# A change to a kernel

A Trainium2 kernel in Tile. Each change is traced through the code before it is run; then its result is given, and at the end why.

## The inputs

From the reference program:

~~~python
kernel_name = 'mk_seq_postln_d2_jaxref_r4_35d30b'
~~~

The reference program's inputs, by name, type and shape:

~~~text
L0_attn_hidden_states: float32 [2, 1024, 512]
L0_attn_W_in: float32 [512, 2096]
L0_attn_conv_w: float32 [1056, 4]
L0_attn_conv_b: float32 [1056]
L0_attn_A_log: float32 [16]
L0_attn_D_skip: float32 [16]
L0_attn_dt_bias: float32 [16]
L0_attn_norm_w: float32 [1024]
L0_attn_W_out: float32 [1024, 512]
L0_ffn_weight: float32 [512, 512]
L0_ffn_scale: float32 [512]
L1_attn_w_y: float32 [512, 512]
L1_attn_b_y: float32 [512]
L1_attn_w_x: float32 [512, 512]
L1_attn_b_x: float32 [512]
L1_attn_conv_w: float32 [4, 512]
L1_attn_conv_b: float32 [512]
L1_attn_a_param: float32 [512]
L1_attn_w_ig: float32 [512, 512]
L1_attn_b_ig: float32 [512]
L1_attn_w_ag: float32 [512, 512]
L1_attn_b_ag: float32 [512]
L1_attn_w_out: float32 [512, 512]
L1_attn_b_out: float32 [512]
L1_ffn_gate_w: int32 [2048, 512]
L1_ffn_gate_scale: float32 [2048]
L1_ffn_up_w: int32 [2048, 512]
L1_ffn_up_scale: float32 [2048]
L1_ffn_down_w: int32 [512, 2048]
L1_ffn_down_scale: float32 [512]
~~~

## The kernel

This version passes the check below.

~~~python
import itertools
from contextlib import ExitStack
import concourse.bass as bass
import concourse.tile as tile
from concourse import mybir
from concourse.masks import make_identity
from concourse._compat import with_exitstack
F32 = mybir.dt.float32
F32R = mybir.dt.float32r
I32 = mybir.dt.int32
AF = mybir.ActivationFunctionType
ALU = mybir.AluOpType
PSUM = bass.MemoryType.PSUM
P = 128
TB = 512
NJ = TB // P
D = 512
NK = D // P
DI = 1024
NX = DI // P
NS = 16
NH = 16
HD = 64
FF = 2048
NF = FF // P
LN_EPS = 1e-5
LOG_FLOOR = -1.0e4
EXP_MAX = 88.72283
@with_exitstack
def model_kernel(ctx: ExitStack, tc: tile.TileContext, t: dict, out: bass.AP):
    nc = tc.nc
    ctx.enter_context(nc.allow_non_contiguous_dma(reason="small parameter columns"))
    BATCH, SEQ, _ = t["L0_attn_hidden_states"].shape
    NBLK = BATCH * SEQ // TB
    BPS = SEQ // TB
    xin = t["L0_attn_hidden_states"].rearrange("b (k j p) d -> (b k) p j d", p=P, j=NJ)
    xout = out.rearrange("b (k j p) d -> (b k) p j d", p=P, j=NJ)
    x_mid = tc.dram_tile([NBLK, P, NJ, D], F32, name="x_mid")
    cp = ctx.enter_context(tc.tile_pool(name="const", bufs=1))
    sp = ctx.enter_context(tc.tile_pool(name="small", bufs=2))
    ps = ctx.enter_context(tc.tile_pool(name="ps", bufs=8, space=PSUM))
    def bank(name):
        return ps.tile([P, 512], F32, tag="mm", name=name)
    first_layer, before_last = ExitStack(), ExitStack()
    op = first_layer.enter_context(tc.tile_pool(name="outer", bufs=1, side="right"))
    mp = before_last.enter_context(tc.tile_pool(name="mamba", bufs=1))
    IN_DIM = t["L0_attn_W_in"].shape[1]
    w_in = mp.tile([P, NK, IN_DIM], F32, tag="w_in", name="w_in")
    L = mp.tile([P, NH, TB], F32, tag="L", name="L")
    def tokens():
        return op.tile([P, NJ, D], F32, tag="x", name="x", bufs=3)
    X = [tokens() for _ in range(3)]
    w_in_src = t["L0_attn_W_in"].rearrange("(k p) c -> p k c", p=P)
    nc.sync.dma_start(X[0][:, 0:2], xin[0][:, 0:2])
    nc.scalar.dma_start(w_in[:, :, 2 * DI : IN_DIM], w_in_src[:, :, 2 * DI : IN_DIM])
    nc.sync.dma_start(X[0][:, 2:NJ], xin[0][:, 2:NJ])
    nc.sync.dma_start(w_in[:, :, DI : 2 * DI], w_in_src[:, :, DI : 2 * DI])
    def column(name, n, pool=cp, dma=nc.scalar):
        c = pool.tile([P, n], F32, tag=name, name=name)
        dma.dma_start(c, t[name].rearrange("(m p) -> p m", p=P))
        return c
    def row(name, n, pool=cp, dma=nc.scalar, tag=None):
        r = pool.tile([P, n], F32, tag=tag or name, name=name)
        dma.dma_start(r, t[name].partition_broadcast(P))
        return r
    dtb = row("L0_attn_dt_bias", NH)
    alog = row("L0_attn_A_log", NH)
    cw_src, cb_src = t["L0_attn_conv_w"], t["L0_attn_conv_b"]
    NBC = 2 * NS
    cwr = cp.tile([NBC, 4], F32, tag="cwr", name="cwr")
    nc.scalar.dma_start(cwr, cw_src[DI : DI + NBC])
    cbr = cp.tile([NBC, 1], F32, tag="cbr", name="cbr")
    nc.scalar.dma_start(cbr, cb_src[DI : DI + NBC].rearrange("(p o) -> p o", o=1))
    nc.sync.dma_start(w_in[:, :, 0:DI], w_in_src[:, :, 0:DI])
    taps = L[:NX, 0, :].rearrange("m (p k) -> m p k", k=4)
    nc.scalar.dma_start(taps, cw_src[0:DI].rearrange("(m p) k -> m p k", p=P))
    vecs = L[: 2 * NX, 1, :P]
    nc.scalar.dma_start(vecs[0:NX], cb_src[0:DI].rearrange("(m p) -> m p", p=P))
    nc.scalar.dma_start(vecs[NX:], t["L0_attn_norm_w"].rearrange("(m p) -> m p", p=P))
    skips = row("L0_attn_D_skip", NH)
    nc.sync.dma_start(X[1], xin[1])
    w_out = op.tile([P, NX, D], F32, tag="w_out", name="w_out")
    nc.sync.dma_start(w_out, t["L0_attn_W_out"].rearrange("(m p) o -> p m o", p=P))
    nc.sync.dma_start(X[2], xin[2])
    ident = cp.tile([P, P], F32, tag="ident", name="ident")
    make_identity(nc, ident)
    ones = cp.tile([P, 1], F32, tag="ones", name="ones")
    nc.gpsimd.memset(ones, 1.0)
    eps = cp.tile([P, 1], F32, tag="eps", name="eps")
    nc.gpsimd.memset(eps, LN_EPS)
    id4 = cp.tile([P, NJ, P], mybir.dt.bfloat16, tag="id4", name="id4")
    nc.vector.tensor_copy(id4, ident.unsqueeze(1).to_broadcast([P, NJ, P]))
    NR = 48
    pick = cp.tile([NR, NH], F32R, tag="pick", name="pick")
    nc.vector.tensor_tensor(pick, ident[:NR, 0:NH], ident[:NR, 32 : 32 + NH], ALU.add)
    pickn = cp.tile([NR, NH, NS], F32R, tag="pickn", name="pickn")
    nc.vector.tensor_copy(
        pickn, pick.bitcast(F32).unsqueeze(2).to_broadcast([NR, NH, NS])
    )
    pickc = cp.tile([NBC, 8, NS], F32, tag="pickc", name="pickc")
    nc.vector.tensor_copy(pickc, ident[:NBC, NS:NBC].unsqueeze(1).to_broadcast([NBC, 8, NS]))
    same = cp.tile([P, 2, HD], F32, tag="same", name="same")
    nc.vector.tensor_reduce(
        same[:, :, 0:1], ident.rearrange("p (r hh n) -> p hh r n", r=4, hh=2),
        axis=mybir.AxisListType.XY, op=ALU.add,
    )
    nc.vector.tensor_copy(same[:, :, 1:HD], same[:, :, 0:1].to_broadcast([P, 2, HD - 1]))
    def columns_of_layer():
        pw = bank("pw")
        for k in range(4):
            nc.tensor.transpose(
                pw[:, k * NX : (k + 1) * NX], taps[:, :, k : k + 1].rearrange("m p o -> m (p o)"),
                ident[:NX, :NX],
            )
        nc.tensor.transpose(pw[:, 4 * NX : 6 * NX], vecs, ident[: 2 * NX, : 2 * NX])
        cols = cp.tile([P, 6, NX], F32, tag="cols", name="cols")
        nc.scalar.copy(cols, pw[:, : 6 * NX].rearrange("p (a m) -> p a m", m=NX))
        dskip = cp.tile([P, NX], F32, tag="dskip", name="dskip")
        for hh in range(2):
            nc.gpsimd.tensor_copy(
                dskip[hh * HD : (hh + 1) * HD, :],
                skips[hh * HD : (hh + 1) * HD].rearrange("p (m two) -> p two m", two=2)[:, hh],
            )
        cwx = cols[:, 0:4, :].rearrange("p k m -> p m k")
        return cwx, cols[:, 4, :], cols[:, 5, :], dskip
    early = bank("early")
    for _ in range(14):
        nc.tensor.matmul(early[:, :P], ident, ident, start=True, stop=True)
    def exponents():
        endless = cp.tile([P, NH], F32, tag="endless", name="endless")
        nc.vector.tensor_scalar(endless, alog, EXP_MAX, LOG_FLOOR, ALU.is_gt, ALU.mult)
        rootA = cp.tile([P, NH], F32, tag="rootA", name="rootA")
        nc.vector.tensor_scalar(rootA, alog, EXP_MAX, None, ALU.is_le)
        nc.vector.tensor_tensor(rootA, rootA, alog, ALU.mult)
        nc.scalar.activation(rootA, rootA, AF.Exp, scale=0.5)
        rootN = cp.tile([P, NH], F32, tag="rootN", name="rootN")
        nc.vector.tensor_scalar(rootN, rootA, -1.0, None, ALU.mult)
        return endless, rootA, rootN
    def softplus(o, z, n):
        def tmp(k):
            return sp.tile([P, n], F32, tag=f"sp{k}", name=f"sp{k}", bufs=1)
        e, r, s, s2, p = (tmp(k) for k in range(5))
        nc.vector.scalar_tensor_tensor(e, z, -1.0, z, ALU.mult, ALU.min)
        nc.scalar.activation(e, e, AF.Exp)
        nc.vector.tensor_scalar(r, e, 2.0, None, ALU.add)
        nc.vector.reciprocal(r, r)
        nc.vector.tensor_tensor(s, e, r, ALU.mult)
        nc.vector.tensor_tensor(s2, s, s, ALU.mult)
        nc.vector.tensor_scalar(p, s2, 1.0 / 15.0, None, ALU.mult)
        for d in (13, 11, 9, 7, 5, 3):
            nc.vector.scalar_tensor_tensor(p, p, 1.0 / d, s2, ALU.add, ALU.mult)
        nc.vector.scalar_tensor_tensor(p, p, 1.0, s, ALU.add, ALU.mult)
        nc.vector.tensor_scalar(r, z, 0.0, None, ALU.max)
        nc.vector.scalar_tensor_tensor(o, p, 2.0, r, ALU.mult, ALU.add)
    def transposed(pool, b, X, tags=("xT",), split=False, bufs=1, by_act=False):
        pieces = [
            pool.tile([P, NK, TB], F32R if split else F32, tag=tag, name=f"{tag}{b}", bufs=bufs)
            for tag in tags
        ]
        xT = pieces[0]
        for k in range(NK):
            pt = bank("pt")
            for j in range(NJ):
                nc.tensor.transpose(
                    pt[:, j * P : (j + 1) * P], X[b][:, j, k * P : (k + 1) * P], ident
                )
            if split:
                nc.scalar.copy(xT[:, k, :], pt)
                nc.vector.tensor_tensor(
                    pieces[1][:, k, :], pt, xT[:, k, :].bitcast(F32), ALU.subtract
                )
            elif k % 2 or by_act:
                nc.scalar.copy(xT[:, k, :], pt)
            else:
                nc.vector.tensor_copy(xT[:, k, :], pt)
        return pieces
    def layernorm(x, n=NJ, engine=nc.vector):
        mv = sp.tile([P, NJ, 2], F32, tag="mv", name="mv")
        for j in range(n):
            st = sp.tile([P, 6], F32, tag="st", name="st", bufs=4)
            nc.vector.bn_stats(st, x[:, j, :])
            nc.vector.bn_aggr(mv[:, j, :], st)
        rs = sp.tile([P, NJ, 1], F32, tag="rs", name="rs")
        nc.scalar.activation(rs[:, :n], mv[:, :n, 1:2], AF.Sqrt, bias=eps)
        nc.vector.reciprocal(rs[:, :n], rs[:, :n])
        for j in range(n):
            engine.tensor_scalar(
                x[:, j, :], x[:, j, :], mv[:, j, 0:1], rs[:, j, :], ALU.subtract, ALU.mult
            )
    def causal_conv(acc, xpad, w):
        for k in range(3):
            nc.vector.scalar_tensor_tensor(
                acc, xpad[:, k : k + TB], w[:, k : k + 1], acc, ALU.mult, ALU.add
            )
    def weave(main, fill, plan, rest=True):
        for i, _ in enumerate(main):
            for _ in range(plan[i] if i < len(plan) else 0):
                next(fill, None)
        for _ in fill if rest else ():
            pass
    def alternate(a, b):
        for step in a:
            yield step
            yield next(a, None)
            yield next(b, None)
        yield from b
    carry = mp.tile([P, NX + 1, 3], F32, tag="carry", name="carry")
    a2 = mp.tile([P, NJ, NR], F32, tag="a2", name="a2")
    nc.vector.memset(a2, 0.0)
    zeros = mp.tile([P, 1], F32, tag="zeros", name="zeros")
    nc.vector.memset(zeros, 0.0)
    def tmp(name):
        return mp.tile([P, TB], F32, tag="tmp", name=name, bufs=6)
    def convolved(pm, n, b, row, w, bias, dst, xpad):
        started(pm, n, b, row, w, bias, dst, xpad)()
    def started(pm, n, b, row, w, bias, dst, xpad):
        if b % BPS == 0:
            nc.gpsimd.memset(xpad[:n, 0:3], 0.0)
        else:
            nc.gpsimd.tensor_copy(xpad[:n, 0:3], carry[:n, row, :])
        acc = tmp("acc")
        nc.scalar.activation(acc[:n, :], pm[:n, :], AF.Identity, bias=bias, scale=w[:, 3:4])
        if b % BPS < BPS - 1:
            nc.gpsimd.tensor_copy(carry[:n, row, :], xpad[:n, TB : TB + 3])
        def rest():
            causal_conv(acc[:n, :], xpad[:n, :], w)
            nc.scalar.activation(dst, acc[:n, :], AF.Silu)
        return rest
    def in_proj(xT, lo, n, name):
        pm = bank(name)
        for k in range(NK):
            nc.tensor.matmul(
                pm[:n, :], w_in[:, k, lo : lo + n], xT[:, k, :],
                start=(k == 0), stop=(k == NK - 1),
            )
        return pm
    def pieces(x):
        r = mp.tile([NR, TB], F32R, tag="rows", name="rows", bufs=2)
        nc.scalar.copy(r, x)
        nc.vector.tensor_tensor(r[32:NR], x[32:NR], r[32:NR].bitcast(F32), ALU.subtract)
        return r
    def head(b, st):
        if b >= 3:
            X.append(tokens())
            nc.sync.dma_start(X[b], xin[b])
        xT = st["xT"] = transposed(mp, b, X, bufs=2, by_act=b > 0)[0]
        pm = bank("pbc")
        half = TB // 2
        for k in range(NK):
            for i in range(2):
                nc.tensor.matmul(
                    pm[i * 64 : i * 64 + NR, :half], w_in[:, k, 2 * DI : IN_DIM],
                    xT[:, k, i * half : (i + 1) * half], start=(k == 0), stop=(k == NK - 1),
                )
        rows = mp.tile([P, 3 + TB], F32, tag="xpad", name="rpad", bufs=3)
        for i in range(2):
            nc.scalar.copy(
                rows[:NR, 3 + i * half : 3 + (i + 1) * half], pm[i * 64 : i * 64 + NR, :half]
            )
        BC = st["BC"] = mp.tile([NBC, TB], F32, tag="BC", name="BC")
        def mix():
            convolved(rows[:, 3:], NBC, b, NX, cwr, cbr, BC, rows)
        if b:
            mix()
        yield
        z = sp.tile([P, NJ, NH], F32, tag="z", name="z")
        dt = st["dt"] = sp.tile([P, NJ, NH], F32, tag="dt", name="dt")
        a = sp.tile([P, NJ, NH], F32, tag="a", name="a")
        pdt = bank("pdt")
        for j in range(NJ):
            nc.tensor.transpose(
                pdt[:, j * NH : (j + 1) * NH], rows[32:NR, 3 + j * P : 3 + (j + 1) * P],
                ident[32:NR, 32:NR],
            )
        nc.vector.tensor_tensor(
            z, pdt[:, : NJ * NH].rearrange("p (j h) -> p j h", h=NH),
            dtb.unsqueeze(1).to_broadcast([P, NJ, NH]), ALU.add,
        )
        softplus(dt.rearrange("p j h -> p (j h)"), z.rearrange("p j h -> p (j h)"), NJ * NH)
        nc.vector.tensor_tensor(a, dt, rootA.unsqueeze(1).to_broadcast([P, NJ, NH]), ALU.mult)
        nc.vector.scalar_tensor_tensor(
            a, a, 1.0e18, rootN.unsqueeze(1).to_broadcast([P, NJ, NH]), ALU.min, ALU.mult
        )
        nc.vector.tensor_tensor(a, a, endless.unsqueeze(1).to_broadcast([P, NJ, NH]), ALU.min)
        for lo in (0, 32):
            nc.vector.tensor_scalar(a2[:, :, lo : lo + NH], a, LOG_FLOOR, None, ALU.max)
        yield
        pa = bank("pa")
        for j in range(NJ):
            nc.tensor.transpose(pa[:NR, j * P : (j + 1) * P], a2[:, j, :], ident)
        dA, cum = tmp("dA")[:NR], tmp("cum")[:NR]
        r = st["r"] = mp.tile([NR, TB], F32R, tag="rows", name="rows", bufs=2)
        nc.scalar.activation(dA, pa[:NR, :], AF.Exp)
        nc.scalar.copy(r, dA)
        if b == 0:
            yield
        nc.vector.tensor_tensor(r[32:NR], dA[32:NR], r[32:NR].bitcast(F32), ALU.subtract)
        nc.vector.memset(r.bitcast(F32).rearrange("r (j t) -> r j t", t=P)[:, :, 0:1], 0.0)
        if b == 0:
            mix()
            yield
        for j in range(NJ):
            w = slice(j * P, (j + 1) * P)
            nc.vector.tensor_tensor_scan(
                cum[:, w], dA[:, w], zeros[:NR].to_broadcast([NR, P]), 1.0, ALU.mult, ALU.add
            )
        st["rc"] = pieces(cum)
        yield
    def parts(b, st):
        xT, BC = st["xT"], st["BC"]
        xc = st["xc"] = op.tile([P, NX, TB], F32, tag="xc", name="xc", bufs=2)
        def inner(m):
            px = in_proj(xT, DI + m * P, P, "px")
            xpad = mp.tile([P, 3 + TB], F32, tag="xpad", name="xpad", bufs=3)
            nc.scalar.copy(xpad[:, 3:], px)
            return started(px, P, b, m, cwx[:, m, :], cbx[:, m : m + 1], xc[:, m, :], xpad)
        def crows():
            pc = bank("pc")
            nc.tensor.matmul(pc, pickc.rearrange("r h n -> r (h n)"), BC, start=True, stop=True)
            st["CT"] = tmp("CT")
            nc.scalar.copy(st["CT"], pc)
        def grams():
            pgm = bank("pgm")
            pbt = bank("pbt")
            for j in range(NJ):
                s = slice(j * P, (j + 1) * P)
                nc.tensor.matmul(pgm[:, s], BC[:NS, s], st["CT"][:NS, s], start=True, stop=True)
                nc.tensor.transpose(pbt[:, j * NS : (j + 1) * NS], BC[:NS, s], ident[:NS, :NS])
            st["gm"] = mp.tile([P, TB], F32, tag="gm", name="gm")
            nc.scalar.copy(st["gm"], pgm)
            st["bt"] = sp.tile([P, NJ, NS], F32, tag="bt", name="bt", bufs=1)
            nc.vector.tensor_copy(
                st["bt"], pbt[:, : NJ * NS].rearrange("p (j n) -> p j n", n=NS)
            )
        def spans():
            cdec = st["cdec"] = mp.tile([P, 2, TB], F32, tag="cdec", name="cdec")
            over = st["over"] = sp.tile([P, 2, NJ], F32, tag="over", name="over")
            for q in range(2):
                pe = bank("pe")
                nc.tensor.matmul(
                    pe, pickn[:, 8 * q : 8 * q + 8, :].rearrange("r h n -> r (h n)"), st["rc"],
                    start=True, stop=True,
                )
                nc.vector.tensor_tensor(cdec[:, q, :], pe, st["CT"], ALU.mult)
                nc.vector.tensor_copy(
                    over[:, q, :].unsqueeze(2),
                    pe.rearrange("p (j t) -> p j t", t=P)[:, :, P - 1 : P],
                )
        def scans(h0):
            for h in range(h0, h0 + 4):
                pl = bank("pl")
                nc.tensor.matmul(
                    pl, pick[:, h : h + 1].to_broadcast([NR, P]), st["r"], start=True, stop=True
                )
                nc.vector.tensor_tensor_scan(
                    L[:, h, :], pl, id4.rearrange("p j t -> p (j t)"), 0.0, ALU.mult, ALU.add
                )
        def weigh(h0):
            w = slice(h0, h0 + 4)
            if "bdec" not in st:
                st["bdec"] = mp.tile([P, NJ, NH, NS], F32, tag="bdec", name="bdec")
            ends = L[:, w, :].rearrange("p h (j t) -> p j h t", t=P)[:, :, :, P - 1 : P]
            nc.vector.tensor_tensor(
                st["bdec"][:, :, w, :], ends.to_broadcast([P, NJ, 4, NS]),
                st["bt"].unsqueeze(2).to_broadcast([P, NJ, 4, NS]), ALU.mult,
            )
            for h in range(h0, h0 + 4):
                nc.gpsimd.tensor_tensor(L[:, h, :], L[:, h, :], st["gm"], ALU.mult)
        return inner, crows, grams, spans, scans, weigh
    def project(b, st):
        inner, crows, grams, spans, scans, weigh = parts(b, st)
        inner(0)()
        crows()
        yield
        inner(1)()
        yield
        grams()
        inner(2)()
        yield
        spans()
        for m in range(3, NX):
            inner(m)()
            if m < 7:
                scans(4 * m - 12)
                weigh(4 * m - 12)
            yield
        st["dtx"] = by_token(st, 0)
        yield
    def opening(st, own, g, coming):
        inner, crows, grams, spans, scans, weigh = parts(0, st)
        first = inner(0)
        later = [inner(1)]
        next(own)
        first()
        next(own)
        later.append(inner(2))
        scans(0)
        later.append(inner(3))
        next(own)
        crows()
        later.pop(0)()
        later.append(inner(4))
        grams()
        spans()
        weigh(0)
        later.pop(0)()
        scans(4)
        weigh(4)
        later.append(inner(5))
        next(g)
        later.pop(0)()
        scans(8)
        weigh(8)
        later.append(inner(6))
        next(coming)
        later.pop(0)()
        scans(12)
        weigh(12)
        later.append(inner(7))
        for conv in later:
            next(g)
            conv()
        st["dtx"] = by_token(st, 0)
    def by_token(st, c):
        dt, xc = st["dt"], st["xc"]
        s = slice(c * P, (c + 1) * P)
        dtx = []
        for q in range(2):
            w = slice(4 * q, 4 * q + 4)
            pt = bank("pxt")
            for i in range(4):
                nc.tensor.transpose(pt[:, i * P : (i + 1) * P], xc[:, 4 * q + i, s], ident)
            dtx.append(mp.tile([P, 8, HD], F32, tag="dtx", name="dtx", bufs=4))
            nc.vector.tensor_tensor(
                dtx[q], pt.rearrange("p (h d) -> p h d", d=HD),
                dt[:, c, 8 * q : 8 * q + 8].unsqueeze(2).to_broadcast([P, 8, HD]), ALU.mult,
            )
            nc.gpsimd.tensor_tensor(
                xc[:, w, s], xc[:, w, s], dskip[:, w].unsqueeze(2).to_broadcast([P, 4, P]),
                ALU.mult,
            )
        return dtx
    def recur(b, H, st):
        cdec, over, bdec, xc, dtx = (st[n] for n in ("cdec", "over", "bdec", "xc", "dtx"))
        for c in range(NJ):
            s = slice(c * P, (c + 1) * P)
            first = b % BPS == 0 and c == 0
            pys = [bank(f"py{i}")[:, : 2 * P].rearrange("p (q t) -> p q t", q=2) for i in range(4)]
            if not first:
                for q in range(2):
                    for i in range(4):
                        w = slice(32 * i, 32 * i + 32)
                        nc.tensor.matmul(
                            pys[i][:, q, :], H[w, q, :], cdec[w, q, s], start=(q == 0), stop=False,
                            skip_group_check=True,
                        )
            for i in range(4):
                for q in range(2):
                    for hh in range(2):
                        h = 8 * q + 2 * i + hh
                        nc.tensor.matmul(
                            pys[i][hh * HD : (hh + 1) * HD, q, :], dtx[q][:, 2 * i + hh, :],
                            L[:, h, s], start=(first and q == 0), stop=(q == 1),
                            skip_group_check=True,
                        )
            if b % BPS < BPS - 1 or c < NJ - 1:
                pst = bank("pst")
                for q in range(2):
                    for i in range(4):
                        h = 8 * q + 2 * i
                        nc.tensor.matmul(
                            pst[32 * i : 32 * i + 32, q * P : (q + 1) * P],
                            bdec[:, c, h : h + 2, :].rearrange("p h n -> p (h n)"),
                            dtx[q][:, 2 * i : 2 * i + 2, :].rearrange("p h d -> p (h d)"),
                            start=True, stop=True, tile_position=(0, 32 * i),
                        )
                Hn = mp.tile([P, 2, P], F32, tag="H", name="H", bufs=2)
                nc.vector.tensor_tensor(
                    Hn, pst[:, : 2 * P].rearrange("p (q d) -> p q d", q=2),
                    same.rearrange("p h d -> p (h d)").unsqueeze(1).to_broadcast([P, 2, P]),
                    ALU.mult,
                )
                if not first:
                    for q in range(2):
                        nc.vector.scalar_tensor_tensor(
                            Hn[:, q, :], H[:, q, :], over[:, q, c : c + 1], Hn[:, q, :],
                            ALU.mult, ALU.add,
                        )
                H = Hn
            for i in range(4):
                y = xc.rearrange("p (q i) t -> p q i t", q=2)[:, :, i, s]
                nc.vector.tensor_tensor(y, y, pys[i], ALU.add)
            if c + 1 < NJ:
                dtx = by_token(st, c + 1)
            yield
        st["H"] = H
    def gates(b, st):
        g = st["g"] = op.tile([P, NX, TB], F32, tag="xc", name="g", bufs=2)
        for m in range(NX):
            pm = in_proj(st["xT"], m * P, P, "pg")
            nc.scalar.activation(g[:, m, :], pm, AF.Silu)
            yield
    def gate(b, st):
        xc, g = st["xc"], st["g"]
        sums = op.tile([P, TB], F32, tag="sums", name="sums")
        for m in range(NX):
            nc.vector.tensor_tensor(xc[:, m, :], xc[:, m, :], g[:, m, :], ALU.mult)
            sq = sums if m == 0 else tmp("sq")
            nc.scalar.activation(sq, xc[:, m, :], AF.Square)
            if m:
                nc.gpsimd.tensor_tensor(sums, sums, sq, ALU.add)
        st["sums"] = sums
    def conclude(b, st):
        xc, sums = st["xc"], st["sums"]
        rms = sp.tile([P, NJ], F32, tag="rms", name="rms")
        for j in range(NJ):
            po = bank("po")
            for m in range(NX):
                nc.tensor.matmul(
                    po, xc[:, m, j * P : (j + 1) * P], w_out[:, m, :],
                    start=(m == 0), stop=(m == NX - 1),
                )
                if m == NX // 2 - 1:
                    yield
            if j == 0:
                pss = bank("pss")
                for i in range(NJ):
                    nc.tensor.matmul(
                        pss[:, i : i + 1], sums[:, i * P : (i + 1) * P], ones,
                        start=True, stop=True,
                    )
                nc.scalar.activation(rms, pss[:, :NJ], AF.Sqrt, bias=eps, scale=1.0 / DI)
                nc.vector.reciprocal(rms, rms)
            nc.vector.scalar_tensor_tensor(
                X[b][:, j, :], po, rms[:, j : j + 1], X[b][:, j, :], ALU.mult, ALU.add
            )
            yield
        layernorm(X[b])
        nc.sync.dma_start(x_mid[b], X[b])
    H, before, st = None, None, {}
    ahead = head(0, st)
    next(ahead)
    endless, rootA, rootN = exponents()
    next(ahead)
    cwx, cbx, normw, dskip = columns_of_layer()
    for b in range(NBLK):
        g, coming = gates(b, st), {}
        if b:
            fill, plan = conclude(b - 1, before), (0, 0, 2, 0, 2, 0, 2, 1, 1)
            ahead = head(b + 1, coming) if b + 1 < NBLK else iter(())
            weave(project(b, st), fill, plan, rest=False)
            weave(recur(b, H, st), alternate(itertools.chain(fill, g), ahead), (3,) * NJ)
        else:
            own, ahead = ahead, head(1, coming)
            opening(st, own, g, ahead)
            turns = (ahead, g, g, ahead, g, g)
            weave(recur(b, H, st), (next(steps, None) for steps in turns), (2, 2, 1, 1))
            for m in range(NX):
                nc.gpsimd.tensor_scalar(
                    w_out[:, m, :], w_out[:, m, :], normw[:, m : m + 1], 1.0, ALU.mult, ALU.mult
                )
        H = st["H"]
        gate(b, st)
        before, st = st, coming
    before_last.close()
    last = (conclude(NBLK - 1, before), first_layer.close)
    xp = ctx.enter_context(tc.tile_pool(name="x", bufs=1, reuse_waits="tile"))
    Y = [xp.tile([P, NJ, D], F32, tag=f"x{i}", name=f"x{i}") for i in range(NBLK)]
    c1 = ctx.enter_context(tc.tile_pool(name="const1", bufs=1, reuse_waits="tile"))
    w_sources = {
        name: t[f"L1_attn_{name}"].rearrange("(k p) o -> p k o", p=P)
        for name in ("w_x", "w_y", "w_ig", "w_ag", "w_out")
    }
    w_f0_source = t["L0_ffn_weight"].rearrange("(k p) o -> p k o", p=P)
    par = {}
    def parameters():
        par["by"] = column("L1_attn_b_y", NK, c1, nc.sync)
        par["bx"] = column("L1_attn_b_x", NK, c1, nc.sync)
        cw1 = par["cw1"] = c1.tile([P, NK, 4], F32, tag="cw1", name="cw1")
        for k in range(4):
            nc.sync.dma_start(cw1[:, :, k], t["L1_attn_conv_w"][k].rearrange("(m p) -> p m", p=P))
        par["cb1"] = column("L1_attn_conv_b", NK, c1, nc.sync)
        apar = column("L1_attn_a_param", NK, c1, nc.sync)
        par["big"] = column("L1_attn_b_ig", NK, c1, nc.sync)
        par["bag"] = column("L1_attn_b_ag", NK, c1, nc.sync)
        par["gs"] = column("L1_ffn_gate_scale", NF, c1, nc.sync)
        par["us"] = column("L1_ffn_up_scale", NF, c1, nc.sync)
        spos = par["spos"] = c1.tile([P, NK], F32, tag="spos", name="spos")
        softplus(spos, apar, NK)
        nc.vector.tensor_scalar(spos, spos, 8.0, None, ALU.mult)
        sneg = par["sneg"] = c1.tile([P, NK], F32, tag="sneg", name="sneg")
        nc.vector.tensor_scalar(sneg, spos, -1.0, None, ALU.mult)
    GW = 512
    NG = FF // GW
    GK = GW // P
    odd = c1.tile([P, NK + 3 * NG * NK], F32, tag="odd", name="odd")
    verdict = []
    def later_layers(exact, last=None):
        suffix = "" if exact else "g"
        WT = F32R if exact else F32
        X = Y
        opened = ExitStack()
        ep = opened.enter_context(
            tc.tile_pool(name="early" + suffix, bufs=1, reuse_waits="tile")
        )
        wp = opened.enter_context(tc.tile_pool(name="w" + suffix, bufs=1, reuse_waits="tile"))
        w_f0 = ep.tile([P, NK, D], F32, tag="wF", name="w_f0" + suffix)
        nc.sync.dma_start(w_f0, w_f0_source)
        for b in range(2):
            nc.sync.dma_start(X[b], x_mid[b])
        w1 = wp.tile([P, 5, NK, D], F32, tag="wA", name="w1" + suffix)
        f0s = par["f0s"] = row("L0_ffn_scale", D, c1, nc.sync, "scale")
        for i, name in enumerate(("w_x", "w_y")):
            nc.sync.dma_start(w1[:, i], w_sources[name])
        nc.sync.dma_start(X[2], x_mid[2])
        if exact:
            parameters()
        f0s, by, bx, cw1, cb1, big, bag, gs, us, spos, sneg = (
            par[n] for n in ("f0s", "by", "bx", "cw1", "cb1", "big", "bag", "gs", "us",
                             "spos", "sneg")
        )
        sources = {
            "wg": t["L1_ffn_gate_w"].rearrange("(k p) (g c) -> g p k c", p=P, c=GW),
            "wu": t["L1_ffn_up_w"].rearrange("(k p) (g c) -> g p k c", p=P, c=GW),
            "wd": t["L1_ffn_down_w"].rearrange("(g k p) o -> g p k o", p=P, k=GK),
        }
        def load_integers(w, which, g):
            for half in range(2):
                st = ep.tile([P, 2, GW], I32, tag="st", name="st" + suffix, bufs=2)
                nc.sync.dma_start(st, sources[which][g, :, 2 * half : 2 * half + 2, :])
                for q in range(2):
                    k = 2 * half + q
                    nc.gpsimd.tensor_scalar(w[:, k, :], st[:, q, :], 1.0, -128.0, ALU.mult, ALU.add)
                    if exact:
                        junk = ep.tile([P, GW], mybir.dt.bfloat16, tag="junk", name="junkw")
                        i = NK + ("wg", "wu", "wd").index(which) * NG * NK + g * NK + k
                        nc.vector.scalar_tensor_tensor(
                            junk, st[:, q, :], -128.0, w[:, k, :].bitcast(F32),
                            ALU.add, ALU.not_equal, accum_out=odd[:, i : i + 1],
                        )
        def weights(pool, which, g):
            w = pool.tile([P, NK, GW], WT, tag=f"{which}{g}", name=f"{which}{g}{suffix}")
            load_integers(w, which, g)
            return w
        if exact:
            wf = ep.tile([P, NK, D], F32R, tag="wg0", name="wfr")
            for k in range(NK):
                nc.vector.tensor_copy(wf[:, k, :], w_f0[:, k, :])
                junk = ep.tile([P, GW], mybir.dt.bfloat16, tag="junk", name="junkf")
                nc.vector.scalar_tensor_tensor(
                    junk, w_f0[:, k, :], 1.0, wf[:, k, :].bitcast(F32),
                    ALU.mult, ALU.not_equal, accum_out=odd[:, k : k + 1],
                )
        else:
            wf = ep.tile([P, NK, D], F32, tag="wg0", name="wfg")
            nc.vector.tensor_copy(wf, w_f0)
        def by_channel(b, X, pieces):
            for k in range(NK):
                pt = bank("pt")
                for j in range(NJ):
                    nc.tensor.transpose(
                        pt[:, j * P : (j + 1) * P], X[b][:, j, k * P : (k + 1) * P], ident
                    )
                nc.scalar.copy(pieces[0][:, k, :], pt)
                if exact:
                    nc.vector.tensor_tensor(
                        pieces[1][:, k, :], pt, pieces[0][:, k, :].bitcast(F32), ALU.subtract
                    )
        def linear(b):
            xT = transposed(ep, b, X, tags=("wu0", "wd0") if exact else ("wu0",), split=exact)
            yield
            o = ep.tile([P, NJ, D], F32, tag="wF", name="o" + suffix)
            ssq = sp.tile([P, NJ], F32, tag="ssq", name="ssq")
            for j in range(NJ):
                po = bank("po")
                for k in range(NK):
                    for x in xT:
                        nc.tensor.matmul(
                            po, x[:, k, j * P : (j + 1) * P], wf[:, k, :],
                            start=(k == 0 and x is xT[0]), stop=(k == NK - 1 and x is xT[-1]),
                        )
                nc.vector.tensor_tensor(o[:, j, :], po, f0s, ALU.mult)
                junk = ep.tile([P, GW], mybir.dt.bfloat16, tag="junk", name="junk2")
                nc.scalar.activation(junk, o[:, j, :], AF.Square, accum_out=ssq[:, j : j + 1])
                if j % 2:
                    yield
            norm = sp.tile([P, NJ], F32, tag="norm", name="norm")
            nc.scalar.activation(norm, ssq, AF.Sqrt)
            v = sp.tile([P, NJ], F32, tag="v", name="v")
            nc.vector.tensor_scalar(v, norm, 1e-7, None, ALU.max)
            f = sp.tile([P, NJ], F32, tag="f", name="f")
            nc.scalar.activation(f, v, AF.Tanh)
            nc.vector.tensor_scalar(v, v, 1e-7, None, ALU.add)
            nc.vector.reciprocal(v, v)
            nc.vector.tensor_tensor(f, f, v, ALU.mult)
            nc.vector.tensor_tensor(norm, norm, f, ALU.mult)
            nc.vector.tensor_scalar(norm, norm, 1e-7, None, ALU.max)
            nc.vector.reciprocal(norm, norm)
            nc.vector.tensor_scalar(norm, norm, 0.99, 1.0, ALU.mult, ALU.min)
            nc.vector.tensor_tensor(f, f, norm, ALU.mult)
            for j in range(NJ):
                nc.vector.scalar_tensor_tensor(
                    X[b][:, j, :], o[:, j, :], f[:, j : j + 1], X[b][:, j, :],
                    ALU.mult, ALU.add,
                )
            layernorm(X[b], engine=nc.gpsimd)
            yield
        if last:
            steps, free = last
            weave(steps, itertools.chain(linear(0), linear(1)), (0, 1, 0, 2, 0, 1, 0, 2, 1))
            free()
        else:
            for _ in itertools.chain(linear(0), linear(1)):
                pass
        nc.sync.dma_start(X[3], x_mid[3])
        for i, name in ((2, "w_ig"), (3, "w_ag"), (4, "w_out")):
            nc.sync.dma_start(w1[:, i], w_sources[name])
        with tc.tile_pool(name="rec" + suffix, bufs=1, side="right", reuse_waits="tile") as rp:
            carry = rp.tile([P, NK, 3], F32, tag="carry", name="carry1")
            last_h = rp.tile([P, NK], F32, tag="last", name="last")
            def product(i, m, rhs):
                pm = bank("p1")
                for k in range(NK):
                    nc.tensor.matmul(
                        pm, w1[:, i, k, m * P : (m + 1) * P], rhs[:, k, :],
                        start=(k == 0), stop=(k == NK - 1),
                    )
                return pm
            def branches(b, st):
                xT = transposed(rp, b, X, by_act=True)[0]
                yield
                cv = st["cv"] = rp.tile([P, NK, TB], F32, tag="cv", name="cv", bufs=2)
                y = st["y"] = rp.tile([P, NK, TB], F32, tag="y", name="y", bufs=2)
                for m in range(NK):
                    pm = product(0, m, xT)
                    xpad = rp.tile([P, 3 + TB], F32, tag="xpad", name="xpad1", bufs=2)
                    if b % BPS == 0:
                        nc.gpsimd.memset(xpad[:, 0:3], 0.0)
                    else:
                        nc.gpsimd.tensor_copy(xpad[:, 0:3], carry[:, m, :])
                    nc.scalar.activation(xpad[:, 3:], pm, AF.Identity, bias=bx[:, m : m + 1])
                    if b % BPS < BPS - 1:
                        nc.gpsimd.tensor_copy(carry[:, m, :], xpad[:, TB : TB + 3])
                    nc.vector.tensor_scalar(
                        cv[:, m, :], xpad[:, 3:], cw1[:, m, 3:4], cb1[:, m : m + 1],
                        ALU.mult, ALU.add,
                    )
                    causal_conv(cv[:, m, :], xpad, cw1[:, m, :])
                    yield
                for m in range(NK):
                    pm = product(1, m, xT)
                    nc.scalar.activation(y[:, m, :], pm, AF.Gelu, bias=by[:, m : m + 1])
                    yield
            def recurrence(b, cv, y, coming):
                first = b % BPS == 0
                gx = rp.tile([P, NK, TB], F32, tag="gx", name="gx")
                ga = rp.tile([P, NK, TB], F32, tag="ga", name="ga")
                al = rp.tile([P, NK, TB], F32, tag="al", name="al")
                for m in range(NK):
                    pm = product(2, m, cv)
                    nc.scalar.activation(gx[:, m, :], pm, AF.Sigmoid, bias=big[:, m : m + 1])
                    nc.gpsimd.tensor_tensor(gx[:, m, :], gx[:, m, :], cv[:, m, :], ALU.mult)
                next(coming, None)
                for m in range(NK):
                    pm = product(3, m, cv)
                    nc.scalar.activation(ga[:, m, :], pm, AF.Sigmoid, bias=bag[:, m : m + 1])
                for m in range(NK):
                    nc.scalar.activation(al[:, m, :], ga[:, m, :], AF.Exp, scale=sneg[:, m : m + 1])
                    nc.scalar.activation(
                        ga[:, m, :], ga[:, m, :], AF.Tanh, scale=spos[:, m : m + 1]
                    )
                    a2 = rp.tile([P, TB], F32, tag="t2", name="a2", bufs=4)
                    nc.gpsimd.tensor_tensor(a2, al[:, m, :], al[:, m, :], ALU.mult)
                    nc.vector.scalar_tensor_tensor(
                        ga[:, m, :], a2, 1.0, ga[:, m, :], ALU.add, ALU.mult
                    )
                for m in range(NK):
                    nc.scalar.activation(ga[:, m, :], ga[:, m, :], AF.Sqrt)
                    if first:
                        nc.vector.memset(ga[:, m, 0:1], 1.0)
                        nc.vector.memset(al[:, m, 0:1], 0.0)
                    nc.vector.tensor_tensor(gx[:, m, :], gx[:, m, :], ga[:, m, :], ALU.mult)
                    hs = rp.tile([P, TB], F32, tag="t2", name="hs", bufs=4)
                    nc.vector.tensor_tensor_scan(
                        hs, al[:, m, :], gx[:, m, :], 0.0 if first else last_h[:, m : m + 1],
                        ALU.mult, ALU.add,
                    )
                    if b % BPS < BPS - 1:
                        nc.vector.tensor_copy(last_h[:, m : m + 1], hs[:, TB - 1 : TB])
                    nc.vector.tensor_tensor(y[:, m, :], y[:, m, :], hs, ALU.mult)
            def project_back(b, y):
                for j in range(NJ):
                    po = bank("po")
                    for k in range(NK):
                        nc.tensor.matmul(
                            po, y[:, k, j * P : (j + 1) * P], w1[:, 4, k, :],
                            start=(k == 0), stop=(k == NK - 1),
                        )
                    r = rp.tile([P, D], F32, tag="t2", name="r1", bufs=4)
                    nc.vector.tensor_tensor(r, po, bout, ALU.add)
                    nc.gpsimd.tensor_tensor(X[b][:, j, :], X[b][:, j, :], r, ALU.add)
                layernorm(X[b])
            st = {}
            weave(branches(0, st), itertools.chain(linear(2), linear(3)), (1,) * 8)
            bout = row("L1_attn_b_out", D, c1, nc.sync, "scale")
            wg, wu, wd = ([weights(ep, which, 0)] for which in ("wg", "wu", "wd"))
            ys = []
            for b in range(NBLK):
                ys.append(st["y"])
                coming = branches(b + 1, st) if b + 1 < NBLK else iter(())
                recurrence(b, st["cv"], ys[b], coming)
                if b:
                    project_back(b - 1, ys[b - 1])
                for _ in coming:
                    pass
            pieces = [
                ep.tile([P, NK, TB], WT, tag=tag, name=f"{tag}_{suffix}")
                for tag in (("wF", "lo") if exact else ("wF",))
            ]
            by_channel(0, X, pieces)
            project_back(NBLK - 1, ys[-1])
            dsc = row("L1_ffn_down_scale", D, c1, nc.sync, "scale")
        with tc.tile_pool(name="ffn" + suffix, bufs=1, side="right", reuse_waits="tile") as fp:
            wA = wp.tile([P, 3 * NK * D], WT, tag="wA", name="wd" + suffix)
            NX4 = NK * TB
            for g in range(1, NG):
                wg.append(weights(fp, "wg", g))
                wu.append(weights(fp, "wu", g))
                w = wA[:, (g - 1) * NX4 : g * NX4].rearrange("p (k c) -> p k c", c=GW)
                load_integers(w, "wd", g)
                wd.append(w)
            def hidden(m):
                g, cols = m // GK, slice(m % GK * P, m % GK * P + P)
                pgu = []
                for w in (wg, wu):
                    pm = bank("pgu")
                    for k in range(NK):
                        for x in pieces:
                            nc.tensor.matmul(
                                pm, w[g][:, k, cols], x[:, k, :],
                                start=(k == 0 and x is pieces[0]),
                                stop=(k == NK - 1 and x is pieces[-1]),
                            )
                    pgu.append(pm)
                sg = fp.tile([P, TB], F32, tag="sg", name="sg", bufs=2)
                nc.scalar.activation(sg, pgu[0], AF.Silu, scale=gs[:, m : m + 1])
                h = fp.tile([P, TB], F32, tag="h", name="h", bufs=2 if exact else 3)
                nc.vector.scalar_tensor_tensor(
                    h, pgu[1], us[:, m : m + 1], sg, ALU.mult, ALU.mult
                )
                if not exact:
                    return [h]
                hh = fp.tile([P, TB], F32R, tag="hh", name="hh", bufs=4)
                nc.scalar.copy(hh, h)
                hl = fp.tile([P, TB], F32R, tag="hl", name="hl", bufs=4)
                nc.vector.tensor_tensor(hl, h, hh.bitcast(F32), ALU.subtract)
                return [hh, hl]
            def down(m, h, po, tokens):
                for j in tokens:
                    for x in h:
                        nc.tensor.matmul(
                            po[j], x[:, j * P : (j + 1) * P], wd[m // GK][:, m % GK, :],
                            start=(m == 0 and x is h[0]), stop=(m == NF - 1 and x is h[-1]),
                        )
            ready = [hidden(0)]
            for b in range(NBLK):
                final = b + 1 == NBLK
                po = [bank(f"po{j}") for j in range(NJ)]
                tail = 4 if final and exact else 2
                for m in range(NF - tail):
                    ready.append(hidden(m + 1))
                    down(m, ready.pop(0), po, range(NJ))
                for m in range(NF - tail + 1, NF):
                    ready.append(hidden(m))
                if not final:
                    down(NF - 2, ready.pop(0), po, range(NJ))
                    by_channel(b + 1, X, pieces)
                    down(NF - 1, ready.pop(0), po, range(NJ))
                    ready.append(hidden(0))
                for j in range(NJ):
                    if final:
                        if j == 0:
                            for i in range(2):
                                for m in range(NF - tail, NF - 1):
                                    down(m, ready[m - NF + tail], po, (i,))
                        for m in range(NF - 1 if j < 2 else NF - tail, NF):
                            down(m, ready[m - NF + tail], po, (j,))
                    r = fp.tile([P, D], F32, tag="r", name="r2", bufs=2)
                    nc.vector.tensor_tensor(r, po[j], dsc, ALU.mult)
                    (nc.vector if final and j > 1 else nc.gpsimd).tensor_tensor(
                        X[b][:, j, :], X[b][:, j, :], r, ALU.add
                    )
                    if final:
                        layernorm(X[b][:, j : j + 1, :], 1)
                        nc.sync.dma_start(xout[b][:, j, :], X[b][:, j, :])
                if not final:
                    layernorm(X[b])
                    nc.sync.dma_start(xout[b], X[b])
                if exact and b == 1:
                    count = sp.tile([P, 1], F32, tag="count", name="count")
                    nc.vector.reduce_sum(count, odd, axis=mybir.AxisListType.X)
                    pc = bank("pc")
                    nc.tensor.matmul(pc[:1, :1], count, ones, start=True, stop=True)
                    flag = sp.tile([1, 1], I32, tag="flag", name="flag")
                    nc.vector.tensor_scalar(flag, pc[:1, :1], 1.0, None, ALU.min)
                    verdict.append(nc.values_load(flag[:1, :1], min_val=0, max_val=1))
        opened.close()
    later_layers(True, last)
    with tc.If(verdict[0] != 0):
        later_layers(False)
_INS = [
    "L0_attn_hidden_states", "L0_attn_W_in", "L0_attn_conv_w", "L0_attn_conv_b", "L0_attn_A_log",
    "L0_attn_D_skip", "L0_attn_dt_bias", "L0_attn_norm_w", "L0_attn_W_out", "L0_ffn_weight",
    "L0_ffn_scale", "L1_attn_w_y", "L1_attn_b_y", "L1_attn_w_x", "L1_attn_b_x", "L1_attn_conv_w",
    "L1_attn_conv_b", "L1_attn_a_param", "L1_attn_w_ig", "L1_attn_b_ig", "L1_attn_w_ag",
    "L1_attn_b_ag", "L1_attn_w_out", "L1_attn_b_out", "L1_ffn_gate_w", "L1_ffn_gate_scale",
    "L1_ffn_up_w", "L1_ffn_up_scale", "L1_ffn_down_w", "L1_ffn_down_scale",
]
_TRANSPOSED = ("L1_ffn_gate_w", "L1_ffn_up_w", "L1_ffn_down_w")
def kernel(**inputs):
    import numpy as _np
    import concourse.bacc as _bacc
    import concourse.tile as _tile
    from concourse import mybir as _mybir
    from concourse.bass_utils import run_bass_kernel_spmd as _run
    nc = _bacc.Bacc("TRN2", target_bir_lowering=False, num_devices=1)
    arrays, aps = {}, {}
    for name in _INS:
        a = _np.asarray(inputs[name])
        a = _np.ascontiguousarray(a.T if name in _TRANSPOSED else a)
        arrays[f"in_{name}_dram"] = a
        aps[name] = nc.dram_tensor(
            f"in_{name}_dram", a.shape, _mybir.dt.from_np(a.dtype), kind="ExternalInput"
        ).ap()
    shape = _np.asarray(inputs["L0_attn_hidden_states"]).shape
    out = nc.dram_tensor("out_0_dram", shape, _mybir.dt.float32, kind="ExternalOutput").ap()
    with _tile.TileContext(nc) as tc:
        model_kernel(tc, aps, out)
    r = _run(nc, [arrays], core_ids=[0])
    return r.results[0]["out_0_dram"]
~~~

## The check

Each version is built for the chip and then run in the instruction-level simulator with its race detector on. The run must end, and the outputs must be finite and agree with the reference within bounds. A version can fail by a data race, a semaphore race, a deadlock, NaN or inf, wrong values, a read of memory that it has not written, or a refusal by the build. The simulator fills memory that was never written with NaN and refuses most reads of bytes that still belong to an earlier tile. Tile gives a tile its slot at its first write; tiles of one tag take their slots in the order in which the code first writes them, while other ready work may be reordered; a deadlock over slots is found when the kernel is built.

## Change 1, to the kernel above

~~~diff
--- before.py
+++ after.py
@@ -291,7 +291,7 @@
         dA, cum = tmp("dA")[:NR], tmp("cum")[:NR]
         r = st["r"] = mp.tile([NR, TB], F32R, tag="rows", name="rows", bufs=2)
         nc.scalar.activation(dA, pa[:NR, :], AF.Exp)
-        nc.scalar.copy(r, dA)
+        nc.scalar.activation(r, pa[:NR, :], AF.Exp)
         if b == 0:
             yield
         nc.vector.tensor_tensor(r[32:NR], dA[32:NR], r[32:NR].bitcast(F32), ALU.subtract)
@@ -304,6 +304,8 @@
             nc.vector.tensor_tensor_scan(
                 cum[:, w], dA[:, w], zeros[:NR].to_broadcast([NR, P]), 1.0, ALU.mult, ALU.add
             )
+        if b == 0:
+            yield
         st["rc"] = pieces(cum)
         yield
     def parts(b, st):
@@ -399,6 +401,7 @@
         next(own)
         crows()
         later.pop(0)()
+        next(own)
         later.append(inner(4))
         grams()
         spans()
@@ -412,10 +415,11 @@
         scans(8)
         weigh(8)
         later.append(inner(6))
+        later.pop(0)()
         next(coming)
-        later.pop(0)()
         scans(12)
         weigh(12)
+        later.pop(0)()
         later.append(inner(7))
         for conv in later:
             next(g)
@@ -539,9 +543,11 @@
         nc.sync.dma_start(x_mid[b], X[b])
     H, before, st = None, None, {}
     ahead = head(0, st)
-    next(ahead)
-    endless, rootA, rootN = exponents()
-    next(ahead)
+    vector_and_scalar = {mybir.EngineType.DVE, mybir.EngineType.Activation}
+    with tc.manual_schedule(engines=vector_and_scalar):
+        next(ahead)
+        endless, rootA, rootN = exponents()
+        next(ahead)
     cwx, cbx, normw, dskip = columns_of_layer()
     for b in range(NBLK):
         g, coming = gates(b, st), {}
@@ -552,13 +558,14 @@
             weave(recur(b, H, st), alternate(itertools.chain(fill, g), ahead), (3,) * NJ)
         else:
             own, ahead = ahead, head(1, coming)
-            opening(st, own, g, ahead)
+            with tc.manual_schedule(engines=vector_and_scalar):
+                opening(st, own, g, ahead)
             turns = (ahead, g, g, ahead, g, g)
             weave(recur(b, H, st), (next(steps, None) for steps in turns), (2, 2, 1, 1))
             for m in range(NX):
-                nc.gpsimd.tensor_scalar(
+                tc.keep_in_program_order(nc.gpsimd.tensor_scalar(
                     w_out[:, m, :], w_out[:, m, :], normw[:, m : m + 1], 1.0, ALU.mult, ALU.mult
-                )
+                ))
         H = st["H"]
         gate(b, st)
         before, st = st, coming
~~~

### Trace

1. The hunks in order.
   - Hunk 1, `head`: `r` (tag "rows", 2 slots) is filled by a second `Exp` from `pa` instead of a copy of `dA`.
   - Hunk 2, `head`: for b == 0, one more `yield` between the `cum` scans and `pieces(cum)`.
   - Hunk 3, `opening`: a `next(own)` after conv 1.
   - Hunk 4, `opening`: conv 4 moves ahead of `next(coming)`, and an added `later.pop(0)()` follows `weigh(12)`. Touches "xpad" (3 slots), "tmp" (6 slots), the list `later` and the generator `g`.
   - Hunk 5: `tc.manual_schedule` for DVE and Activation around the first two steps of `head(0)` and `exponents()`.
   - Hunk 6: the same around `opening`, and `tc.keep_in_program_order` around the `w_out` scalings on GpSimd.

2. Hunk 1. Is the operand legal, and does `r` keep its meaning? `nc.scalar.activation(r, pa[:NR, :], AF.Exp)` reads PSUM and writes SBUF, both open to ScalarE. `r` is [48, 512] and `pa[:NR, :]` is [48, 512]. The same function on the same input is stored in F32R, so `dA[32:NR] - r[32:NR]` is still the low part left by rounding. The memset of column 0 of each 128 follows as before. `pa` gains one reader and `dA` loses one. This closes.

3. Hunks 2 and 3. Do the resumptions of `own` match its yields? For b = 0 the yields stand after: the rows copy, `a2`, `r`, `mix()`, the scans, and `st["rc"] = pieces(cum)`, six in all. Two `next(ahead)` run before the loop. `opening` calls `next(own)` before `first()`, after `first()`, before `crows()`, and after conv 1, four in all. The sixth call sets `st["rc"]` before `spans()` reads it. No StopIteration is raised. For b = 1 the new yield is skipped, so `head(1)` has yields after `mix()`, after `a2` and at the end: three. One `next(coming)` plus two `ahead` in `turns` makes three. This closes.

4. Hunks 4 and 6, "xpad" slots. If DVE and ScalarE follow code order, it is enough that a tile's last reader comes before the first write that needs its slot. The order is:
   - rpad0, pad0, pad1: three live.
   - `first()` ends pad0 and `mix()` ends rpad0. inner(2) and inner(3) then make pad1, pad2, pad3: three live.
   - conv 1 ends pad1; inner(4): 2, 3, 4.
   - conv 2; inner(5): 3, 4, 5.
   - conv 3; inner(6): 4, 5, 6.
   - conv 4 now runs before `next(coming)`, so rpad1 joins 5 and 6: three live. With the old order it would have been a fourth.
   - `mix()` of `head(1)` ends rpad1; conv 5; inner(7): 6 and 7.
   The count never passes 3, so no cycle arises here.

5. "tmp" slots, 6. acc0, acc1 and dA are live; acc0 ends at `first()`. The mix accumulator comes and goes. acc2 and acc3 are added, then cum: acc1, acc2, acc3, dA, cum are five. dA ends with the scans. `crows()` adds CT: acc1, acc2, acc3, cum, CT, again five. conv 1 ends acc1 and `pieces(cum)` ends cum; inner(4) gives acc2, acc3, acc4, CT. Later at most three accumulators are live along with one of `head(1)`. The limit of 6 holds.

6. Single-slot and two-slot tags. "rows" holds `r` and `rc` of block 0; the third comes in the recur weave after `scans(12)` and `spans()`. "BC" has one slot: the second BC is written in `next(coming)`, after `crows()` and `grams()` of block 0 were coded. "xT" has two slots, and `head(1)` takes the second. None makes a waiter precede its releaser in program order. Each PSUM bank is evacuated in the same piece of code that fills it.

7. Does the shorter `later` list change anything else? The closing loop is `for conv in later: next(g); conv()`, so the number of `g` steps equals the length of `later`.
   - Before: appended 1 to 7, popped 1, 2, 3, 4; the list is [5, 6, 7], so three `next(g)`.
   - After: popped 1, 2, 3, 4, 5; the list is [6, 7], so two `next(g)`.
   All eight convolutions (0 to 7) still run, so `xc` is complete.

8. How many steps does `g` need? `gates` runs `for m in range(NX)` with NX = 1024 / 128 = 8, and writes `g[:, m, :]` before each `yield`. Eight resumptions are needed to write m = 0..7.
   - In `opening`: one `next(g)` after `later.append(inner(5))`, plus the loop.
   - In the weave of block 0: `turns = (ahead, g, g, ahead, g, g)` gives four.
   - Before: 1 + 3 + 4 = 8. After: 1 + 2 + 4 = 7.
   The plan (2, 2, 1, 1) sums to six, the length of `turns`.

9. Does anything drain the eighth step? `weave` with `rest=True` exhausts `fill`, but `fill` is `(next(steps, None) for steps in turns)`, which ends after six items and does not iterate `g` itself. For b = 0 no `itertools.chain(fill, g)` is built; that line stands in the `if b:` branch. At b = 1 the name is rebound by `g, coming = gates(b, st), {}`. So the Silu for m = 7 of block 0 is never emitted.

10. Who reads those bytes? After the weave, `gate(b, st)` runs `for m in range(NX)` and, at m = 7, `nc.vector.tensor_tensor(xc[:, m, :], xc[:, m, :], g[:, m, :], ALU.mult)`. `g[:, 7, :]` is 128 partitions x 512 floats with no writer. The tile has tag "xc" in pool "outer" with two slots; `xc` of block 0 holds the first and `g` of block 0 is the first tile in the second. The pool is the first opened on the right side, so no earlier tile wrote there. The bytes are never-written memory, filled with NaN by the simulator. The product would go on to `sums`, to `conclude(0)` and to `X[0]`.

11. Hunk 5 and the rest of hunk 6. In the first block `exponents()` needs only `alog`, and the second `next(ahead)` uses `rootA`, `rootN` and `endless` after they are assigned. `columns_of_layer()` lies between the two ordered blocks and feeds `cwx` and `cbx` before `inner(0)`. The inner working of `manual_schedule` and `keep_in_program_order` is not printed; the `w_out` scaling keeps its operands, and its reader `conclude` comes later in code.

12. Weighing. The slot counts fit program order, so no deadlock is seen. The missing eighth gate step is certain on every schedule: block 0's `gate` reads `g[:, 7, :]`, which nothing wrote. The forecast is a read of never-written memory, which could also be reported as the NaN that it yields; the read is the first event.

Verdict before the run: it reads memory that it has not written, or goes out of bounds (chance of passing: 3 in 100).

### Result

The version read memory that it had not written, or went out of bounds.

~~~text
RuntimeError: Attempt to read data for sbuf tensor g_406 (id: 68) accessed memory that's uninitialized
~~~

## Trying a fix

Steps 7 to 10 found this fault. `g_406` in the message is the tile named `g` of `gates`; its slice m = 7 lacks a writer, with seven resumptions for eight steps. The repair pairs the added `later.pop(0)()` with the `next(g)` it took from the closing loop.

~~~diff
--- before.py
+++ after.py
@@ -420,4 +420,5 @@
         scans(12)
         weigh(12)
+        next(g)
         later.pop(0)()
         later.append(inner(7))
~~~

The resumptions of `g` become 1 + 1 + 2 + 4 = 8, so every slice is written before `gate` reads it. The added step takes one PSUM bank, which its own Silu empties, and no "xpad" or "tmp" slot; its `xT` is still held and its "xc" slot is already taken. What remains is a second fault that the first hid, such as an order under `manual_schedule`; the build reached the simulator, which makes that less likely. Chance of passing: 92 in 100.

The patched version passed the check.

The run confirms that eight resumptions of `g` in block 0 clear the read; the patched version was not run on a chip. The patch cures the fault by emitting the missing Silu and adds no order beyond it. The early convolutions, the second `Exp`, the extra `yield`, the manual schedule and the ordered `w_out` scalings are all kept, though none of them was tested alone. The printed code shows no other place to mend.

## Why change 1 failed

`gates` writes one slice per resumption, so the places that resume `g` in block 0 must add up to at least NX = 8 before `gate` reads it. In the passing kernel the three entries left in `later` made up the sum, since each brought its own `next(g)`. An entry newly popped ahead of that loop takes one `next(g)` away, and that step has to be put back somewhere before `gate(b, st)` is coded; it need not stand beside the pop. The rule comes from the code's count and the message; the message names no instruction, but the multiply in `gate` is the only line that reads the tile `g`. On a chip (not run) the gate would multiply an eighth of block 0's channels by whatever SBUF held, so the harm is real.

The trace in hindsight. Steps 7 to 10 decided it, and they hold. Step 4 is false in "`mix()` of `head(1)` ends rpad1": the second step of `head(1)` still reads `rows` in its `pdt` transposes, and that step runs in `turns`, so rpad1 is live beside pads 6 and 7 at inner(7); the count still never passes 3. Step 6 is false in "Each PSUM bank is evacuated in the same piece of code that fills it": bank `early` is filled by 14 matmuls and never read, which does not bear on the result.

The failing run settles that the build found no slot deadlock. The patched version keeps the manual schedule and the second Exp, so neither fails the check there. Step 11 left the inner working of `manual_schedule` and `keep_in_program_order` open, rightly, since it is not printed.

To carry over. When a change moves work out of a loop that also advances a generator, recount every resumption of that generator against the slices its consumer reads, and check whether any later code really exhausts it.
